# A change to a kernel

A Trainium2 kernel in raw Bass. Each change is traced through the code before it is run; then its result is given, and at the end why.

## The inputs

From the reference program:

~~~python
kernel_name = 'mk_flamingo_gated_d2_seqx_r8_c0b0f7'
~~~

The reference program's inputs, by name, type and shape:

~~~text
x: float32 [64, 64, 256]
ctx_512: float32 [64, 64, 64]
g_xattn: float32 [2]
g_ffn: float32 [2]
L0_ffn_gate_w: float32 [64, 256]
L0_ffn_gu_w: float32 [64, 128, 256]
L0_ffn_dp_w: float32 [64, 256, 64]
L0_ffn_sh_gate_w: float32 [64, 256]
L0_ffn_sh_up_w: float32 [64, 256]
L0_ffn_sh_down_w: float32 [256, 64]
L0_ffn_sh_gate1_w: float32 [1, 256]
L1_xattn_Wc: float32 [256, 256]
L1_xattn_bc: float32 [256]
L1_ffn_w_fc: float32 [1024, 256]
L1_ffn_w_proj: float32 [256, 1024]
~~~

## The kernel

This version passes the check below. Parts that the changes do not touch are left out, as marked.

~~~python
import numpy as np
import concourse.bass as bass
from concourse import mybir
ALU = mybir.AluOpType
ACT = mybir.ActivationFunctionType
AX = mybir.AxisListType
F32 = mybir.dt.float32
F16 = mybir.dt.float16
BF16 = mybir.dt.bfloat16
I32 = mybir.dt.int32
RMAX = bass.bass_isa.ReduceOp.max
P = 128
B, S, H = 64, 64, 256
C = 64
NT = B * S // P
G = 4
E, I = 64, 64
NPAIR = E // 2
CH = 512
NCH = B * S // CH
# ... lines 21 to 31 left out
HALF = (14, 18)
HT = HALF[0]
HX = max(HALF)
FROM = (0, HT, NT)
GT = 4
TILES = tuple(-(-(8 * n + E - 1) // GT) * GT for n in HALF)
TMAX = max(TILES)
NG = TILES[0] // GT
NGG = sum(TILES) // GT
# ... lines 41 to 45 left out
EPS = 1e-5
# ... lines 47 to 57 left out
NXG = 4
# ... lines 59 to 63 left out
def const_columns():
    at, out = 0, {}
    for name, width in (("ident", P), ("ones0", 8), ("ones1", 4), ("part0", 2), ("part1", 1)):
        out[name] = (at, width)
        at += width
    return out, at
def attention_table():
# ... lines 71 to 77 left out
    for layer, (nk, d) in enumerate(LAYERS):
        put(f"ones{layer}", np.arange(nk)[None, :] % 2 == (r >= S))
        rp = 2 * P // nk
        put(f"part{layer}", (r % 64 // rp == np.arange(64 // rp)[None, :]) * (r % rp < 2 * d))
    return t
def route_columns():
    at, out = 0, {}
    for name, width in (("tri", P), ("ones", P), ("ident", P), ("eid", E), ("base", E), ("upto", E), ("below", E), ("part", E)):
        out[name] = (at, width)
        at += width
    return out, at
def route_table():
# ... lines 90 to 102 left out
    put("part", (r == np.arange(E)[None, :]) / P)
    return t
def tile_columns():
    at, out = 0, {}
    for name, width in (("tix", TMAX), ("t128", TMAX), ("thr", HX), ("ebase", 1)):
        out[name] = (at, at + width)
        at += width
    return out, at
# ... lines 111 to 121 left out
def own_table():
    r, out = np.arange(P)[:, None], []
    for nk, d in LAYERS:
        out.append(np.repeat(-1.0 * (r % (2 * P // nk) - 2 * d == np.arange(2)[None, :]), S, axis=1))
# ... lines 126 to 132 left out
def inside(t):
    return not known(t) or 0 <= t < NT
def past(t, n):
    return not known(t) or t >= n
def sweep(eng, step, last, lead=4):
# ... lines 138 to 142 left out
    for t in range(NT - 4, last + 1):
# ... lines 144 to 157 left out
def flamingo_block(nc, x_in, ctx, ctxT, gates, consts, wpairs, wsmall, wshdown, wc_in, bc_in, wfc_in, wproj_in, out):
    sb = lambda name, shape, dt=F32: nc.alloc_sbuf_tensor(name, shape, dt)
# ... lines 160 to 166 left out
    KDS = sb("KDS", [P, 2 * NKD, 2 * S])
# ... lines 168 to 171 left out
    epsilon = sb("epsilon", [P, 1])
# ... lines 173 to 175 left out
    mv = sb("mv", [P, 4, 2])
    mvr, ver, rsr = sb("mvr", [P, NT, 2]), sb("ver", [P, NT, 1]), sb("rsr", [P, NT, 1])
    ve = sb("ve", [P, 4, 1])
# ... lines 179 to 198 left out
    XG = [carve([G, P]) for _ in range(NXG)]
    Q1 = [carve([G, P], F16) for _ in range(2)]
    Q2 = [carve([G, P]) for _ in range(2)]
    K16 = [carve([2, 4 * S], F16) for _ in range(2)]
# ... lines 203 to 265 left out
    W8X = ver[:, 0:8 * (HALF[1] - 16), :].rearrange("p (t k) a -> p t (k a)", k=8)
# ... lines 267 to 297 left out
    bank8 = nc.alloc_psum_tensor("bank", [P, 8 * 512], F32)
    bank = [bank8[:, n * 512:(n + 1) * 512] for n in range(8)]
# ... lines 300 to 325 left out
    d_x, d_kd, d_ctx = ([sem(f"{n}{part}") for part in range(parts)] for n, parts in (("d_x", 3), ("d_kd", 2), ("d_ctx", 3)))
    PARTS = ((0, 8), (8, 24), (24, B))
    d_wf, ve2, rs2 = sem("d_wf"), sem("ve2"), sem("rs2")
# ... lines 329 to 333 left out
    lnames = ("stats", "mv", "ve", "rs", "out")
    LNA = {n: sem("ln_" + n) for n in lnames}
    LND = {n: sem("lnd_" + n) for n in ("stats", "mv", "out")}
    names = ("t1_ready", "q_ready", "vd_set", "vd_ready", "k16_ready", "mx_ready", "mx_done", "t2_ready", "q2_ready",
# ... lines 338 to 341 left out
    STAT_BASE = [0, NT, 2 * NT, 0]
    LNS = [LNA, LNA, LNA, LND]
    xv = x_in.rearrange("(n p) h -> p n h", p=P)
    ov = out.rearrange("(n p) h -> p n h", p=P)
    def gu_view(t, at):
        return RW[:, bass.ds(2 * t, 2), at:at + KT * P].rearrange("p e (m i) -> p e m i", i=I)
    def tile_x(t):
        return x[:, bass.ds(t, 1), :].rearrange("p a h -> p (a h)") if not known(t) else x[:, t, :]
    def attention_shape(layer):
        nk, d = LAYERS[layer]
        return nk, d, nk // 2, C + nk, G * nk * S // 512, nk // 4
    def value_blocks(layer, j, half):
        nk, d = LAYERS[layer]
        return VD[j][half * S:(half + 1) * S].rearrange("p b (n h w) -> p b n h w", h=2, w=P // nk)[:, :, :, half, 0:d]
    def value_rows(layer, t, half):
        d = LAYERS[layer][1]
        return V[half * S:(half + 1) * S, bass.ds(t * 2, 2), :].rearrange("p b (n r) -> p b n r", r=2 * d)[:, :, :, half * d:(half + 1) * d]
# ... lines 359 to 361 left out
    R_ = {n: sem("r_" + n) for n in rnames}
    TABLE_DONE = 4 * NHALF + 11
    TOP = ("top", "negated", "replaced", "mask", "sum")
    INNER_STEPS = ("gate", "product", "low", "gain")
    PLACE = ("weighted", "position", "first8", "index")
    def top_at(step, t):
        return len(TOP) * t + TOP.index(step) + 1
    def inner_at(step, t):
        return len(INNER_STEPS) * t + INNER_STEPS.index(step) + 1
    def place_at(step, t):
        return len(PLACE) * t + PLACE.index(step) + 1
    mnames = ("xd", "gu", "sl", "in", "ih", "ih2", "il", "dn", "ye", "ya", "ix", "key", "key8", "wt8", "wt", "cb", "w8")
    M = {n: sem("m_" + n) for n in mnames}
    fnames = ("mxt", "mxr", "mxs", "tp_ready", "xf_ready", "am_done", "amx", "ams", "abs_ready", "c_done", "sx_ready", "u_done", "x8_ready",
              "wam", "was", "wabs", "wc_done", "wu_done", "w8_ready", "hm_done",
              "hr", "fs", "h_ready", "r_ready", "hs_ready", "hc_done", "hu_done", "h8_ready", "y_ready", "y_done")
    F = {n: sem("f_" + n) for n in fnames}
    with nc.Block() as block:
        def kd_done(t, q, layer):
            nk = LAYERS[layer][0]
            each = 16 * nk // NKD
            before = 0 if layer == 0 else 16 * LAYERS[0][0] * NT // NKD
            return before + each * (t + NKD - q) if known(t) else t * each + (before + each * (NKD - q))
        FILLS = 16 * NHALF * (NPAIR - 1)
        IX_DONE = NHALF + NT + 1
        ADDS = 8
        BIAS_FROM, BIAS_DONE = 8, 19
        def group_at(g):
            return int(g >= NG), (g - NG if g >= NG else g) * GT
        def half_of(t):
            return int(t >= HT)
# ... lines 393 to 398 stand in the diff
            sp.dma_start(x[:, 0:4, :], xv[:, 0:4, :]).then_inc(d_x[0], 16)
            for n, g in enumerate(gates):
                sp.dma_start(gate[:, 2 * n:2 * n + 2], g.rearrange("(a d) -> a d", a=1).to_broadcast([P, 2])).then_inc(d_small, 16)
            def own_rows(layer):
                nk, d = LAYERS[layer]
                a = CW + RCW + TCW + layer * 2 * S
                rp = 2 * P // nk
                for n in range(nk // 2):
                    at = slice(n * rp + 2 * d, n * rp + 2 * d + 2)
                    sp.dma_start(KDS[at], consts[at, a:a + 2 * S].unsqueeze(1).to_broadcast([2, 2 * NKD, 2 * S])).then_inc(d_own, 16)
            def keys(g, layer, first=0, last=None):
                nk, d = LAYERS[layer]
                if g >= 2:
                    sp.wait_ge(A[layer]["sc_ready"], 4 * (g - 1) * nk // 2)
                for k in range(first, last or nk):
                    at = k // 2 * (2 * P // nk) + k % 2 * d
                    sp.dma_start(KDS[at:at + d, g % 2 * 8:g % 2 * 8 + 8, k % 2 * S:(k % 2 + 1) * S],
                                 ctxT[k * d:(k + 1) * d, 8 * g * S:8 * (g + 1) * S].rearrange("c (b s) -> c b s", b=8)).then_inc(d_kd[g % 2], 16)
            def values(part, halves=(0, 1)):
                b0, b1 = PARTS[part]
                for half in halves:
                    sp.dma_start(V[half * S:(half + 1) * S, b0:b1, :], ctx[b0:b1].rearrange("b t c -> t b c")).then_inc(d_ctx[part], 16)
            sp.wait_ge(kd_zero, 1)
            own_rows(0)
            keys(0, 0)
            values(0)
            def pair(n, dst, done):
                sp.dma_start(dst[0].rearrange("p m e i -> p (m e i)"), wpairs[:, bass.ds(n, 1), 0:KT * 2 * P].rearrange("p a w -> p (a w)")).then_inc(done, 16)
                for half in range(2):
                    sp.dma_start(dst[1][half * I:(half + 1) * I], wpairs[:, bass.ds(n, 1), KT * 2 * P:PW].rearrange("(e i) a w -> i e (a w)", e=2)).then_inc(done, 16)
            for n in range(2):
# ... lines 430 to 434 left out
            def pads(n):
                e0, e1 = E * n // (NPAIR - 2), E * (n + 1) // (NPAIR - 2)
                for h in range(NHALF):
                    pad = xs[h][0:E * RS, :].rearrange("(e r) w -> r e w", r=RS)[0:P]
                    sp.dma_start(pad[:, e0:e1, :], ZERO.unsqueeze(1).to_broadcast([P, e1 - e0, XW])).then_inc(d_fill, 16)
                    if n == 0:
                        sp.dma_start(xs[h][E * RS:E * RS + P, :], ZERO).then_inc(d_fill, 16)
            for n in range(2, NPAIR):
# ... lines 443 to 449 left out
                if n in (2, 3):
                    at = slice(12 + 10 * (n - 2), 22 + 10 * (n - 2))
                    sp.dma_start(x[:, at, :], xv[:, at, :]).then_inc(d_x[2], 16)
# ... lines 453 to 498 left out
                    for t in range(2):
                        keys(t, 1)
                    sp.dma_start(bc, bc_in.rearrange("(a d) -> a d", a=1)).then_inc(d_late, 16)
            sp.wait_ge(M["cb"], ADDS * HT)
            values(0)
            sp.wait_ge(M["dn"], NGG)
            sp.dma_start(WF, wfc_in).then_inc(d_wf, 16)
            sp.dma_start(WP, wproj_in).then_inc(d_wf, 16)
            sp.dma_start(wc, wc_in).then_inc(d_late, 16)
            values(1)
            sp.wait_ge(A[1]["sc_ready"], LAYERS[1][0] // 2)
            values(2)
            for t in range(2, NT // 4):
                keys(t, 1)
            with sp.Fori(0, NCH) as c:
                for i in range(2):
                    sp.wait_ge(F["y_done"], 2 * c + i + 1)
                    stand_alone(sp, side_s)
                    sp.dma_start(ov[:, bass.ds(c * TPC + 2 * i, 2), :], YO[i].rearrange("p (a h) -> p a h", h=H)).then_inc(stored[i], 16)
            for i in range(2):
                sp.wait_ge(stored[i], 16 * NCH)
        @block.gpsimd
        def _(pool):
            pool.memset(neghalf[:, :], -0.5).then_inc(half_set, 1)
            pool.memset(epsilon[:, :], EPS).then_inc(half_set, 1)
            pool.memset(ZERO, 0.0).then_inc(half_set, 1)
            pool.wait_ge(half_set, 3)
            def rstd(t, j, layer):
                n, l = STAT_BASE[layer] + t + 1, LNS[layer]
                pool.wait_ge(l["mv"], n)
                pool.tensor_tensor(ve[:, j, :], mv[:, j, 1:2], epsilon[:, :], ALU.add).then_inc(l["ve"], 1)
# ... lines 530 to 545 stand in the diff
                hk = nk // 2
                ones = cv(f"ones{layer}")
                if layer == 0:
                    pool.wait_ge(d_small, 16 * 3)
                else:
                    pool.wait_ge(M["gu"], NGG * GT)
                for j in range(2):
                    pool.memset(VD[j].rearrange("p b w -> p (b w)"), 0.0).then_inc(a["vd_set"], 1)
                for q in range(NXG):
                    pool.memset(XG[q].rearrange("p g w -> p (g w)"), 0.0).then_inc(a["vd_set"], 1)
                pool.wait_ge(a["vd_set"], 2)
                for j in range(2):
                    for b in range(2):
                        pool.tensor_copy(VD[j][:, b, :].rearrange("p (k w) -> p k w", k=nk)[:, :, d], ones).then_inc(a["vd_set"], 1)
                def step(t, q):
                    j = q % 2
                    if layer == 0 and inside(t - 1):
                        pool.wait_ge(whi_done, 2 * t)
                        stand_alone(pool, side_v)
                        pool.tensor_tensor(gu_view(t - 1, SW), stage[1 - j][0].rearrange("p m e i -> p e m i"), gu_view(t - 1, 0), ALU.subtract).then_inc(wlo_done, 1)
                    if layer == 0 and inside(t + 3):
                        rstd(t + 3, 1 - j, 0)
                    if layer == 1 and (inside(t + 4) or inside(t - 3)):
                        deviations(t, j)
                    if layer == 0 and inside(t + 1):
                        if known(t) and t in (-1, 3, 11):
                            pool.wait_ge(d_ctx[(-1, 3, 11).index(t)], 32)
                        if past(t, 1):
                            pool.wait_ge(a["pv_ready"], t)
                            stand_alone(pool, side_v)
                        pool.tensor_tensor(VD[1 - j].rearrange("p b (n h w) -> p (b n) h w", h=2, w=P // nk)[:, :, :, 0:d],
                                           V[:, bass.ds((t + 1) * 2, 2), :].rearrange("p b (n h d) -> p (b n) h d", h=2, d=d),
                                           ones[:, 0:2].unsqueeze(1).unsqueeze(3).to_broadcast([P, 2 * npair, 2, d]), ALU.mult).then_inc(a["vd_ready"], 1)
                    if layer == 0 and inside(t - 1):
                        pool.wait_ge(wlo_done, 2 * t - 1)
                        stand_alone(pool, side_v)
                        pool.wait_ge(a["vd_ready"], min(t + 2, NT) if known(t) else t + 2)
                        stand_alone(pool, side_v)
                        pool.tensor_tensor(RW[I:P, bass.ds(2 * t - 2, 2), KT * P:SW], stage[1 - j][1][I:P],
                                           RW[I:P, bass.ds(2 * t - 2, 2), KT * P:SW], ALU.subtract).then_inc(wlo_done, 1)
                        pool.wait_ge(wlo_done, 2 * t)
                        stand_alone(pool, side_v)
                if layer == 0:
                    sweep(pool, step, LAST[layer], 12)
                else:
                    for t in range(-3, LAST[layer] + 1):
                        if t == -3:
                            deviations(t - 1, 0)
                        if t >= 1:
                            for n in range(asked(t), min(asked(t) + 2, asked(t + 1))):
                                gather(8 * HT + n)
                        step(t, t % NKD)
                        if t == -3:
                            for i in range(2):
                                pool.wait_ge(d_ys[i], 16 * len(range(i, NGG, 2)))
# ... lines 601 to 607 stand in the diff
                    pool.wait_ge(got[n % NGOT], got_count(n % NGOT, n))
                if k == 0 and t >= NSLOT:
                    pool.wait_ge(M["cb"], ADDS * (t - NSLOT + 1))
                pool.indirect_dma_start(SLOTS[half_of(t)][t % NSLOT][:, k * H:(k + 1) * H], None, ys[half_of(t)],
                                        bass.IndirectOffsetOnAxis(ap=idx[:, t, k:k + 1], axis=0)).then_inc(got[n % NGOT], 16)
            attention(0, A[0])
            pool.wait_ge(A[0]["x_done"], NT)
            def batch_deviations(t):
                n, l = STAT_BASE[1] + t + LNB, LNS[1]
                pool.wait_ge(l["mv"], n)
                pool.tensor_tensor(ver[:, t:t + LNB, :], mvr[:, t:t + LNB, 1:2], epsilon[:, :].unsqueeze(1).to_broadcast([P, LNB, 1]), ALU.add).then_inc(l["ve"], LNB)
                pool.wait_ge(l["ve"], n)
                pool.tensor_tensor(rsr[:, t:t + LNB, :], ver[:, t:t + LNB, :], neghalf[:, :].unsqueeze(1).to_broadcast([P, LNB, 1]), ALU.pow).then_inc(l["rs"], LNB)
            batch_deviations(0)
            for t in range(NT):
                if t in (1, 3, 5):
                    batch_deviations((t + 1) // 2 * LNB)
                pool.wait_ge(R_["lo"], t + 1)
                pool.wait_ge(R_["place"], place_at("index", t))
                for n in range(t * 8, t * 8 + 8):
                    if n >= NSENT:
                        pool.wait_ge(sent[n % NSENT], 16 * (n // NSENT))
                    pool.indirect_dma_start(xs[half_of(t)], bass.IndirectOffsetOnAxis(ap=at_row[:, t, n % 8:n % 8 + 1], axis=0), ROW[t % NROW], None).then_inc(sent[n % NSENT], 16)
            for i in range(NSENT):
                pool.wait_ge(sent[i], sent_count(i, NT))
            pool.wait_ge(M["wt"], 1)
            pool.memset(KDS[:, :, :].rearrange("p b t -> p (b t)"), 0.0).then_inc(kd_zero, 1)
            pool.wait_ge(M["ix"], IX_DONE)
            for i in range(2):
                pool.wait_ge(d_ys[i], 16 * len(range(i, NG, 2)))
# ... lines 638 to 640 left out
            def rounded_x(c):
# ... lines 642 to 644 left out
                pool.tensor_tensor(uu, uu, cc, ALU.add).then_inc(F["u_done"], 1)
# ... lines 646 to 651 left out
        def _(act):
# ... lines 653 to 660 left out
            def attention(layer, a):
                nk, d, npair, w, nmx, nsc = attention_shape(layer)
                act.wait_ge(a["vd_set"], 6 + NXG)
                def exps(t, j, n):
                    if past(t, 2):
                        act.wait_ge(a["pv_ready"], t - 1)
                    act.wait_ge(a["sc_ready"], t * npair + n + 1)
                    act.activation(EX[4 * j + n], bank[4 + n], ACT.Exp, scale=d ** -0.5).then_inc(a["ex_ready"], 1)
                def step(t, q):
# ... lines 670 to 673 left out
                    if inside(t):
                        for n in range(npair // 2):
# ... lines 676 to 679 left out
                    if inside(t):
                        for n in range(npair // 2, npair):
# ... lines 682 to 715 left out
            def high(t):
                act.wait_ge(LNA["out"], NT + t + 1)
# ... lines 718 to 798 left out
                    act.activation(UX[c % NCX].rearrange("p (k t) -> p k t", k=KT), XF[:, :, c * CH:(c + 1) * CH], ACT.Copy,
                                   scale=FS[:, 11:12]).then_inc(F["sx_ready"], 1)
            for c in range(NCH):
                magnitudes(c)
            act.wait_ge(F["fs"], 1)
            def squares(c, j):
                def square(f):
                    n = c * NFP + f
                    act.wait_ge(F["r_ready"], n + 1)
                    if past(c, 1) or f >= 2:
                        act.wait_ge(F["hu_done"], n - 1)
                    act.activation(HS[f % 2], R[f % 2], ACT.Square).then_inc(F["hs_ready"], 1)
                for f in range(NFP):
                    if past(c, 1) or f >= 2:
                        act.wait_ge(F["hs_ready"], c * NFP + f - 1)
                    act.wait_ge(F["h_ready"], NCH * NF // FGRP + c * NF + 2 * f + 2)
                    act.activation(R[f % 2], bank8[:, f % 2 * 2 * CH:(f % 2 + 1) * 2 * CH], ACT.Relu, scale=FS[:, 22:23]).then_inc(F["r_ready"], 1)
                    if f:
                        square(f - 1)
                square(NFP - 1)
            tiles(act, NCH, squares)
        @block.vector
        def _(dve):
            def stats(t, j, layer):
                n, l = STAT_BASE[layer] + t + 1, LNS[layer]
                dve.bn_stats(st[:, j, :], tile_x(t)).then_inc(l["stats"], 1)
                dve.wait_ge(l["stats"], n)
                stand_alone(dve, side_v)
                dve.bn_aggr(mv[:, j, :], st[:, j, :]).then_inc(l["mv"], 1)
            def batch_stats(t):
                n, l = STAT_BASE[1] + t + 1, LNS[1]
# ... lines 830 to 835 stand in the diff
                    dve.wait_ge(l["rs"], t + 1)
                dve.tensor_scalar(dst, src, mv[:, j, 0:1], rs[:, j, :], ALU.subtract, ALU.mult).then_inc(l["out"], 1)
            def biggest(dst, src, done):
                dve.tensor_reduce(dst, src, AX.X, ALU.max, apply_absolute_value=True).then_inc(done, 1)
            def spread(k, n):
                dve.wait_ge(F["mxt"], n)
                dve.tensor_reduce(FS[0:k, 4:5], TURNED[n - 1][0:k, :], AX.X, ALU.max).then_inc(F["mxr"], 1)
                dve.wait_ge(F["mxr"], n)
                dve.tensor_copy(SPREAD[0:k, :], FS[0:k, 4:5].to_broadcast([k, P])).then_inc(F["mxs"], 1)
            def weight_scales(s):
                if s == 0:
                    dve.wait_ge(d_wf, 32)
                    biggest(FS[:, 1:2], WF, F["wam"])
                elif s == 1:
                    biggest(FS[:, 2:3], WP, F["wam"])
                elif s == 2:
                    spread(2, 1)
                else:
                    dve.wait_ge(F["amx"], 1)
                    dve.tensor_scalar(FS[:, 9:11], BACK[0][:, 0:2], 1.0 / FP8_MAX, 1e-6, ALU.mult, ALU.max).then_inc(F["was"], 1)
                    dve.wait_ge(F["was"], 1)
                    dve.reciprocal(FS[:, 12:14], FS[:, 9:11]).then_inc(F["was"], 1)
                    dve.wait_ge(F["was"], 2)
                    dve.tensor_scalar(FS[:, 18:20], FS[:, 12:14], GRID, None, ALU.mult).then_inc(F["was"], 1)
            def quantise(src, inv, cc, uu, n, kind):
                dve.wait_ge(F[{"w": "wabs", "": "abs_ready"}[kind]], n + 1)
                dve.tensor_scalar(cc, cc, FLOOR, None, ALU.max).then_inc(F[kind + "c_done"], 1)
                dve.wait_ge(F[kind + "c_done"], n + 1)
                dve.scalar_tensor_tensor(uu, src, inv, cc, ALU.mult, ALU.add).then_inc(F[kind + "u_done"], 1)
            def weight_rounding(n):
                part = slice((n % 2) * 2 * CH, (n % 2 + 1) * 2 * CH)
                src = (WF, WP)[n // 2][:, part]
                dst = (WF8, WP8)[n // 2].rearrange("p k f -> p (k f)")[:, part]
                quantise(src, FS[:, 12 + n // 2:13 + n // 2], CW8[n % 2], UW8[n % 2], n, "w")
                dve.wait_ge(F["wu_done"], n + 1)
                dve.tensor_tensor(dst, UW8[n % 2], CW8[n % 2], ALU.subtract).then_inc(F["w8_ready"], 1)
            def attention(layer, a):
                nk, d, npair, w, nmx, nsc = attention_shape(layer)
                gpu, hk = G // nmx, nk // 2
                ln = 0 if layer == 0 else 2
                if layer == 0:
                    dve.memset(KDS[:, :, :].rearrange("p b t -> p (b t)"), 0.0).then_inc(kd_zero, 1)
                    dve.wait_ge(tanh_done, 1)
                    dve.wait_ge(half_set, 3)
                else:
                    dve.wait_ge(tanh_done, 1)
                dve.wait_ge(d_own, 16 * (npair if layer == 0 else 6))
                def heads(ap):
                    return ap.rearrange("p (k g d) -> p g k d", g=G, d=d)
                def maxima(t, q, u):
                    gp, r = u // 2, u % 2
                    dve.wait_ge(a["mx_ready"], t * nmx + u + 1)
                    n, rp = npair // 2, P // npair
                    dve.tensor_reduce(XG[q][:, gp * 2 * gpu:(gp + 1) * 2 * gpu, :].rearrange("p g (m w) -> p g m w", w=rp)[:, :, r * n:(r + 1) * n, 2 * d:2 * d + 2],
                                      bank[2 + r].rearrange("p (g n k t) -> p g n k t", n=n, k=2, t=S),
                                      AX.X, ALU.max).then_inc(a["mx_done"], 1)
                o = bank[1].rearrange("p (g k w) -> p g k w", g=G, k=nk)
                def inverse(t):
                    dve.wait_ge(a["ot_ready"], t + 1)
                    dve.reciprocal(RC[:, :, 0:nk], o[:, :, :, d]).then_inc(a["rc_done"], 1)
                def weighted(t, j):
                    dve.wait_ge(a["rc_done"], t + 1)
                    dve.tensor_tensor(heads(ON[j]), o[:, :, :, 0:d],
                                      RC[:, :, 0:nk].unsqueeze(3).to_broadcast([P, G, nk, d]), ALU.mult).then_inc(a["on_ready"], 1)
                def query(t, j, q):
                    norm(t, j, ln, XG[q].rearrange("p g (n w) -> p g n w", n=npair)[:, :, :, 0:2 * d].rearrange("p g n (k d) -> p g n k d", d=d),
                         tile_x(t).rearrange("p (n k g d) -> p g n k d", n=npair, g=G, d=d))
                def short_keys(t, q):
                    if past(t, 2):
                        dve.wait_ge(a["mx_ready"], (t - 1) * nmx)
                    dve.wait_ge(d_kd[q // 4], kd_done(t, q, layer))
                    stand_alone(dve, side_v)
                    for n in range(nk // 4):
                        mm = dve.tensor_scalar(K16[q % 2][:, :, n * 2 * S:(n + 1) * 2 * S], KD[q], cv(f"part{layer}")[:, n:n + 1], None, ALU.mult)
                    mm.then_inc(a["k16_ready"], 1)
                def first_step(t, q):
                    j = q % 2
                    if inside(t + 1):
                        maxima(t + 1, (q + 1) % NXG, 0)
                        maxima(t + 1, (q + 1) % NXG, 1)
                    if inside(t - 2):
                        inverse(t - 2)
                    if inside(t + 3):
                        if known(t) and t == -3:
                            dve.wait_ge(d_x[0], 16)
                        if known(t) and t == 1:
# ... lines 922 to 924 left out
                        dve.bn_stats(st[:, 1 - j, :], tile_x(t + 3)).then_inc(LNA["stats"], 1)
                    if inside(t - 2):
                        weighted(t - 2, j)
                    if inside(t + 3):
                        dve.wait_ge(LNA["stats"], t + 4)
                        stand_alone(dve, side_v)
                        dve.bn_aggr(mv[:, 1 - j, :], st[:, 1 - j, :]).then_inc(LNA["mv"], 1)
# ... lines 932 to 936 left out
                    if inside(t - 2):
                        dve.wait_ge(a["on_ready"], t - 1)
                        dve.scalar_tensor_tensor(tile_x(t - 2), ON[j], tg[:, 0:1], tile_x(t - 2), ALU.mult, ALU.add).then_inc(a["x_done"], 1)
# ... lines 940 to 944 left out
                def second_step(t, q):
# ... lines 946 to 949 left out
                    sums_within(t, 0)
                    if inside(t - 2):
                        inverse(t - 2)
                    sums_within(t, 1)
                    if inside(t - 2):
                        weighted(t - 2, j)
                    sums_within(t, 2)
                    if inside(t - 3):
                        dve.wait_ge(a["y_ready"], t - 2)
                        dve.scalar_tensor_tensor(tile_x(t - 3), bank[6][:, H:2 * H], tg[:, 1:2], tile_x(t - 3), ALU.mult, ALU.add).then_inc(a["x_done"], 1)
                    if inside(t + 2):
                        short_keys(t + 2, (q + 2) % NKD)
                    sums_within(t, 3)
                    if t + 4 >= 1 and (inside(t + 3) or inside(t - 4)):
                        dve.wait_ge(rs2, t + 4)
                    if inside(t - 4):
                        if past(t, 6):
                            dve.wait_ge(F["tp_ready"], t - 5)
                        norm(t - 4, 2 + j, 3, XD[j], tile_x(t - 4))
                    if inside(t + 3):
                        query(t + 3, 1 - j, (q + 3) % NXG)
                    if inside(t - 4):
                        dve.wait_ge(LND["out"], t - 3)
                        dve.tensor_reduce(AM[:, bass.ds(t - 4, 1)], XD[j], AX.X, ALU.max, apply_absolute_value=True).then_inc(F["am_done"], 1)
                    sums_within(t, 4)
                    if inside(t - 3):
                        dve.wait_ge(a["x_done"], t - 2)
                        stats(t - 3, 3 - j, 3)
                    sums_within(t, 5)
                    if inside(t + 4):
# ... lines 980 to 989 stand in the diff
                            weight_scales(t + 1)
                        if 2 <= t < 4:
                            weight_scales(t)
                        if 5 <= t < 9:
                            weight_rounding(t - 5)
            attention(0, A[0])
            dve.wait_ge(A[0]["x_done"], NT)
            dve.wait_ge(d_route, 16 * 2)
            dve.tensor_copy(small_h[:, :, 0:E], smf[:, :, 0:E]).then_inc(R_["small"], 1)
            dve.tensor_copy(small_h[:, :, E:E + 1], smf[:, :, E + 2 * I:E + 2 * I + 1]).then_inc(R_["small"], 1)
            dve.wait_ge(R_["small"], 2)
            dve.tensor_tensor(small_l[:, :, 0:E], smf[:, :, 0:E], small_h[:, :, 0:E], ALU.subtract).then_inc(R_["small"], 1)
            dve.tensor_tensor(small_l[:, :, E:E + 1], smf[:, :, E + 2 * I:E + 2 * I + 1], small_h[:, :, E:E + 1], ALU.subtract).then_inc(R_["small"], 1)
            dve.wait_ge(R_["split"], 1)
            dve.tensor_tensor(RW[:, E, SW:EW].rearrange("p (k w) -> p k w", k=KT), smf[:, :, E:E + 2 * I],
                              RW[:, E, 0:KT * P].rearrange("p (k w) -> p k w", k=KT), ALU.subtract).then_inc(R_["split"], 1)
            def shared_weights():
                dve.wait_ge(R_["shared"], 1)
                dve.tensor_tensor(RW[I:P, E, KT * P:SW], shared[I:P], RW[I:P, E, KT * P:SW], ALU.subtract).then_inc(R_["shared"], 1)
            def normalise(t):
                if t >= 2:
                    dve.wait_ge(R_["lo"], t - 1)
                l = LNS[1]
                dve.wait_ge(l["rs"], STAT_BASE[1] + t + 1)
                dve.tensor_scalar(XN[t % 2], tile_x(t), mvr[:, t, 0:1], rsr[:, t, :], ALU.subtract, ALU.mult).then_inc(l["out"], 1)
            def low(t):
                dve.wait_ge(R_["hi"], t + 1)
                dve.tensor_tensor(ROW[t % NROW][:, H:2 * H], XN[t % 2], ROW[t % NROW][:, 0:H], ALU.subtract).then_inc(R_["lo"], 1)
            def shared_inner(t):
                dve.wait_ge(R_["sth"], t + 1)
                dve.scalar_tensor_tensor(SGU[0:I], STH[0:I], 1.0, bank[6][0:I, 0:P], ALU.add, ALU.mult).then_inc(R_["inner"], 1)
# ... lines 1021 to 1029 left out
            def shared_gain(t):
# ... lines 1031 to 1034 left out
                dve.tensor_scalar(sg[j], th[j], 1.0, gain_scale, ALU.add, ALU.mult).then_inc(R_["inner"], 1)
            def shared_out(t):
# ... lines 1037 to 1039 left out
                dve.scalar_tensor_tensor(tile_x(t), bank[7][:, 0:H], sg[j], tile_x(t), ALU.mult, ALU.add).then_inc(R_["xadd"], 1)
            def top(t):
# ... lines 1042 to 1060 left out
                dve.tensor_tensor(SUM[1 - j], before, MK[j], ALU.add).then_inc(R_["top"], 1)
            def places(t):
# ... lines 1063 to 1069 left out
                dve.scalar_tensor_tensor(P1[:, t, :], bank[4 + j][:, 0:E], 1.0, MK[j], ALU.add, ALU.mult).then_inc(R_["place"], 1)
# ... lines 1071 to 1073 left out
                dve.tensor_scalar(at_row[:, t, :], p8[j], -1.0, None, ALU.add).then_inc(R_["place"], 1)
# ... lines 1075 to 1097 left out
            dve.tensor_reduce(ntw[0:E], GTC[0:E], AX.X, ALU.add).then_inc(R_["table"], 1)
# ... lines 1099 to 1104 left out
            dve.tensor_tensor(OFF, bank[5][:, 0:NHALF * E].rearrange("p (h e) -> p h e", h=NHALF), rcv("base").unsqueeze(1).to_broadcast([P, NHALF, E]),
# ... lines 1106 to 1116 left out
            for h in range(NHALF):
                dve.scalar_tensor_tensor(RO[0:1, h, :], bank[7][0:1, h * TMAX:(h + 1) * TMAX], -1.0, tcv("t128")[0:1], ALU.mult, ALU.add).then_inc(R_["table"], 1)
# ... lines 1119 to 1121 left out
            dve.scalar_tensor_tensor(RO[0:1], est, float(RS), RO[0:1], ALU.mult, ALU.add).then_inc(R_["table"], 1)
            dve.wait_ge(R_["table"], 4 * NHALF + 10)
            dve.tensor_scalar(TAB[0:1, :, 1, :], RO[0:1], float(E * RS), None, ALU.min).then_inc(R_["table"], 1)
            def own_places(h):
                own = P1[:, FROM[h]:FROM[h + 1], :]
                dve.scalar_tensor_tensor(own, OFF[:, h:h + 1, :].to_broadcast([P, HALF[h], E]), float(P), own, ALU.mult, ALU.add).then_inc(M["ix"], 1)
# ... lines 1128 to 1130 left out
            def own_index():
                dve.wait_ge(M["ix"], NHALF + NT)
                dve.wait_ge(d_fill, FILLS)
                dve.tensor_scalar(idx[:, :, :], P8, -1.0, None, ALU.add).then_inc(M["ix"], 1)
            def keys_of(n):
# ... lines 1136 to 1139 left out
                dve.scalar_tensor_tensor(EB, u, 0.0, rcv("eid").unsqueeze(1).to_broadcast([P, 2, E]), ALU.is_gt, ALU.mult).then_inc(M["key"], 1)
                dve.wait_ge(M["key"], k + 1)
                dve.scalar_tensor_tensor(KA, u, 0.125, EB, ALU.mult, ALU.add).then_inc(M["key"], 1)
# ... lines 1143 to 1149 left out
                dve.scalar_tensor_tensor(KB, KB, 2.0 ** 17, EB, ALU.mult, ALU.add).then_inc(M["key"], 1)
# ... lines 1151 to 1177 left out
            def shares(n):
                step = 2 ** 23 + 2 ** 22
                if n == 0:
                    dve.wait_ge(M["key8"], NT // 2)
                    dve.tensor_scalar(flat(W8), flat(K8A), float(step), None, ALU.add).then_inc(M["wt8"], 1)
# ... lines 1183 to 1188 left out
                if n == 2:
                    dve.wait_ge(M["wt8"], 4)
                    dve.scalar_tensor_tensor(flat(K8A), flat(K8B), 2.0 ** -17, flat(K8A), ALU.mult, ALU.add).then_inc(M["wt8"], 1)
                    dve.wait_ge(M["wt8"], 5)
                    dve.tensor_reduce(SUW, K8A, AX.X, ALU.add).then_inc(M["wt8"], 1)
                if n == 3:
# ... lines 1195 to 1199 left out
                    dve.tensor_tensor(W8, K8A, SUW.unsqueeze(2).to_broadcast([P, NT, 8]), ALU.mult).then_inc(M["wt"], 1)
# ... lines 1201 to 1203 left out
                if g < NHALF:
                    own_places(g)
                elif g < NHALF + 8:
                    for t in range(4 * (g - NHALF), 4 * (g - NHALF) + 4):
                        own_first8(t)
                elif g == NHALF + 8:
                    own_index()
                elif NHALF + 9 <= g < NHALF + 9 + NT:
                    n = g - NHALF - 9
                    (keys_of, keys_first8)[n % 2](n // 2)
                elif NHALF + 9 + NT <= g < NHALF + 11 + NT:
                    for n in range(2):
                        shares(2 * (g - NHALF - 9 - NT) + n)
                elif g == NHALF + 11 + NT:
                    dve.wait_ge(M["wt"], 1)
                    dve.tensor_copy(W8L, W8[:, HT:HT + 16, :]).then_inc(M["w8"], 1)
                    dve.tensor_copy(W8X, W8[:, HT + 16:NT, :]).then_inc(M["w8"], 1)
            def combine(m):
                t, n = m // ADDS, m % ADDS
                w = (W8[:, t, :] if t < HT else W8L[:, t - HT, :] if t < HT + 16 else W8X[:, t - HT - 16, :])
                rows = SLOTS[half_of(t)][t % NSLOT].rearrange("p (k h) -> p k h", k=8)
                if n == 0:
                    got_all(dve, t)
                    if t == HT:
                        dve.wait_ge(M["w8"], 2)
                else:
                    dve.wait_ge(M["cb"], m)
                dve.scalar_tensor_tensor(tile_x(t), rows[:, n, :], w[:, n:n + 1], tile_x(t), ALU.mult, ALU.add).then_inc(M["cb"], 1)
            def sums_beside(g, part):
                first, last = (min(max((4 * (g - NG - 8) + part + z) * HT * ADDS // (4 * (NGG - NG - 8)), 0), HT * ADDS) for z in range(2))
                for m in range(first, last):
# ... lines 1235 to 1241 stand in the diff
                dve.wait_ge(R_["tp"], NT + 2 * g + 2)
                if g >= 2:
                    dve.wait_ge(M["gu"], (g - 1) * GT)
                dve.tensor_copy(XTP[g % 2][:, 2:4], tpm[1]).then_inc(M["xd"], 1)
            turned_rows(0)
            for j in range(2):
                dve.memset(IL[j][I:P].rearrange("p q t -> p (q t)"), 0.0).then_inc(il_zero, 1)
            for g in range(NGG + 1):
                j = g % 2
                if g + 1 < NGG:
                    turned_rows(g + 1)
                sums_beside(g, 0)
                if g < NGG:
                    dve.wait_ge(M["gu"], (g + 1) * GT)
                    dve.wait_ge(M["sl"], g + 1)
                    if g >= 2:
                        dve.wait_ge(M["ih"], g - 1)
                        dve.wait_ge(M["il"], g - 1)
                    dve.tensor_tensor(IN[j], gub[j][I:P, :], SL[j], ALU.mult).then_inc(M["in"], 1)
                sums_beside(g, 1)
                if g >= 1:
                    i = g - 1
                    dve.wait_ge(M["dn"], i + 1)
                    if i >= 2:
                        dve.wait_ge(d_ys[i % 2], 16 * (i // 2))
                    dve.tensor_copy(YS[i % 2][:, 0:2, :], yb[i % 2][0]).then_inc(M["ye"], 1)
                sums_beside(g, 2)
                if g < NGG:
                    dve.wait_ge(M["ih"], g + 1)
                    if g >= 2:
# ... lines 1272 to 1298 left out
            def largest(c, half):
                n = 2 * c + half
                dve.wait_ge(F["h_ready"], n + 1)
                dve.tensor_reduce(HM[:, n:n + 1], bank8[:, half * FGRP * CH:(half + 1) * FGRP * CH], AX.X, ALU.max).then_inc(F["hm_done"], 1)
# ... lines 1303 to 1310 left out
            dve.tensor_reduce(FS[:, 6:7], HM[:, :], AX.X, ALU.max).then_inc(F["hr"], 1)
# ... lines 1312 to 1339 left out
            def finish(c, j):
                for i in range(2):
# ... lines 1342 to 1344 left out
                    dve.scalar_tensor_tensor(YO[i], bank[4 + 2 * j + i][:, :], FS[:, 23:24],
                                             x[:, bass.ds(c * TPC + 2 * i, 2), :].rearrange("p a h -> p (a h)"),
                                             ALU.mult, ALU.add).then_inc(F["y_done"], 1)
# ... lines 1348 to 1350 left out
        def _(pe):
# ... lines 1352 to 1356 left out
            def attention(layer, a):
                nk, d, npair, w, nmx, nsc = attention_shape(layer)
                gpu, hk = G // nmx, nk // 2
                if layer == 0:
                    pe.wait_ge(d_small, 16 * 3)
                ln = STAT_BASE[0 if layer == 0 else 2]
                def maxima(t, j, gp):
                    if past(t, 1) or gp >= 1:
                        pe.wait_ge(a["mx_done"], t * nmx + 2 * gp)
                    stand_alone(pe, side_p)
                    last = [None, None]
                    for g in range(2 * gpu):
                        for b in range(2):
                            for r in range(2):
                                rows = slice(r * 64, (r + 1) * 64)
                                last[r] = pe.matmul(bank[2 + r][b * S:(b + 1) * S, g * hk * S:(g + 1) * hk * S],
                                                    Q1[j][rows, gp * 2 * gpu + g, b * S:(b + 1) * S], K16[j][rows, b, 0:hk * S],
                                                    start=True, stop=True)
                    for mm in last:
                        mm.then_inc(a["mx_ready"], 1)
                def scores(t, q):
                    if past(t, 1):
                        pe.wait_ge(a["ex_ready"], t * npair)
                    rp = P // npair
                    for b in range(2):
                        for n in range(npair):
                            rows = slice(n * rp, (n + 1) * rp)
                            mm = pe.matmul(bank[4 + n][:, b * 256:(b + 1) * 256], KD[q][rows, b, :], Q2[q % 2][rows, :, b * S:(b + 1) * S],
# ... lines 1385 to 1387 left out
                def values(t, j):
                    pe.wait_ge(a["vd_ready"], (layer + 1) * (t + 1))
                    pe.wait_ge(a["ex_ready"], (t + 1) * npair)
                    if past(t, 1):
                        pe.wait_ge(a["on_ready"], t)
                    cg = P // npair
                    for b in range(2):
                        for n in range(npair):
# ... lines 1396 to 1398 left out
                def step(t, q):
# ... lines 1400 to 1413 left out
                    if inside(t + 1):
                        for gp in range(1, nmx // 2):
                            maxima(t + 1, 1 - j, gp)
                    if inside(t + 2):
                        pe.wait_ge(LNA["out"], ln + t + 3)
                        if past(t, -1):
                            pe.wait_ge(a["q2_ready"], min(t + 1, NT) if known(t) else t + 1)
                        for g in range(G):
                            mm = pe.transpose(bank[0][:, g * P:(g + 1) * P], XG[(q + 2) % NXG][:, g, :], ident)
# ... lines 1423 to 1425 left out
                    if inside(t + 1):
                        pe.wait_ge(a["mx_done"], (t + 2) * nmx)
                        pe.wait_ge(a["q_ready"], min(t + 3, NT) if known(t) else t + 3)
                        for g in range(G):
                            mm = pe.transpose(bank[0][:, g * P:(g + 1) * P], XG[(q + 1) % NXG][:, g, :], ident)
# ... lines 1431 to 1442 left out
                    if inside(t - 2) and layer == 1:
# ... lines 1444 to 1447 left out
                        pe.matmul(bank[6][:, H:2 * H], one16[0:BK].to_broadcast([BK, P]), BROW, start=True, stop=False)
# ... lines 1449 to 1451 left out
                    if layer == 1 and inside(t - 4):
                        pe.wait_ge(LND["out"], t - 3)
# ... lines 1454 to 1458 left out
                pe.wait_ge(d_own, 16 * (npair if layer == 0 else 6))
# ... lines 1460 to 1526 left out
            for h in range(NHALF):
                o = bank[5][:, h * E:(h + 1) * E]
                pe.matmul(o, ntf[0:E, h:h + 1].to_broadcast([E, P]), rcv("below")[0:E, :], start=True, stop=False)
                mm = pe.matmul(o, padf[0:E, h:h + 1].to_broadcast([E, P]), rcv("part")[0:E, :], start=False, stop=True)
# ... lines 1531 to 1604 left out
            def hidden(c, f, at):
                for k in range(KT):
                    mm = pe.matmul(bank[at][:, :], WF8[:, k, f * P:(f + 1) * P], X8[:, k, bass.ds(c * CH, CH)],
# ... lines 1608 to 1654 left out
def kernel(**inputs):
# ... lines 1656 to 1665 left out
    arrays = {
        "x": a["x"].reshape(B * S, H),
        "ctx": ctx,
        "ctxT": ctx.transpose(2, 0, 1).reshape(C, B * S),
# ... lines 1670 to 1686 left out
    out = nc.dram_tensor("out", (B * S, H), F32, kind="ExternalOutput").ap()
# ... lines 1688 to 1690 left out
    return r.results[0]["out"].reshape(B, S, H)
~~~

## The check

Each version is built for the chip and then run in the instruction-level simulator with its race detector on. The run must end, and the outputs must be finite and agree with the reference within bounds. A version can fail by a data race, a semaphore race, a deadlock, NaN or inf, wrong values, a read of memory that it has not written, or a refusal by the build. The simulator fills memory that was never written with NaN and refuses most reads of bytes that still belong to an earlier tile. The race detector takes semaphore waits and drains, with what follows from them, as order. Queue order serves between TensorE's matmuls and transposes, except in the row-tile case below; on another engine it does not order a compute instruction's write after an earlier compute instruction's read, whatever the distance. It also counts as data races, when nothing orders them, two engines on one PSUM bank and 32-partition quadrant, reads included; two matmuls from different row tiles of one tiling mode into one bank and quadrant; and two Pool instructions in which different Q7 cores both read or both write the same 16 partitions, the cores being counted from each operand's start partition. A wait on an engine's compute instruction covers its earlier compute instructions. Most reads of SBUF or PSUM bytes last written under another tensor's name are refused, padding included.

## Change 1, to the kernel above

~~~diff
--- before.py
+++ after.py
@@ -393,6 +393,9 @@
         def got_all(eng, tile):
             for i in range(NGOT):
                 eng.wait_ge(got[i], got_count(i, 8 * (tile + 1)))
+        def columns_of(t, j):
+            a, z = (j if inside(t + 4) else 3 - j), (3 - j if inside(t - 3) else j)
+            return slice(min(a, z), max(a, z) + 1, abs(z - a) or 1), 1 + (a != z)
         @block.sync
         def _(sp):
             sp.dma_start(cst[:, :], consts[:, 0:CW]).then_inc(d_small, 16)
@@ -530,16 +533,8 @@
                 pool.wait_ge(l["ve"], n)
                 pool.tensor_tensor(rs[:, j, :], ve[:, j, :], neghalf[:, :], ALU.pow).then_inc(l["rs"], 1)
             def deviations(t, j):
-                n = t + 5
-                if inside(t + 4):
-                    pool.wait_ge(LNA["mv"], STAT_BASE[2] + t + 5)
-                if inside(t - 3):
-                    pool.wait_ge(LND["mv"], t - 2)
-                a, z = (j if inside(t + 4) else 3 - j), (3 - j if inside(t - 3) else j)
-                at = slice(min(a, z), max(a, z) + 1, abs(z - a) or 1)
-                k = 1 + (a != z)
-                pool.tensor_tensor(ve[:, at, :], mv[:, at, 1:2], epsilon[:, :].unsqueeze(1).to_broadcast([P, k, 1]), ALU.add).then_inc(ve2, 1)
-                pool.wait_ge(ve2, n)
+                at, k = columns_of(t, j)
+                pool.wait_ge(ve2, t + 5)
                 pool.tensor_tensor(rs[:, at, :], ve[:, at, :], neghalf[:, :].unsqueeze(1).to_broadcast([P, k, 1]), ALU.pow).then_inc(rs2, 1)
             def attention(layer, a):
                 nk, d, npair, w, nmx, _ = attention_shape(layer)
@@ -601,7 +596,7 @@
                         for n in range(asked(t) + (2 if t >= 1 else 0), asked(t + 1)):
                             gather(8 * HT + n)
             def asked(t):
-                return max(2 * (t + 3), 0) if t < 0 else min(7 + (8 * HALF[1] - 7) * t // 25, 8 * HALF[1])
+                return 0 if t < -2 else min(8 + ADDS * HALF[1] * (t + 1) // 29, ADDS * HALF[1])
             def gather(n):
                 t, k = n // 8, n % 8
                 if n >= NGOT:
@@ -830,6 +825,13 @@
                 dve.bn_stats(st[:, t % 4, :], tile_x(t)).then_inc(l["stats"], 1)
                 dve.wait_ge(l["stats"], n)
                 dve.bn_aggr(mvr[:, t, :], st[:, t % 4, :]).then_inc(l["mv"], 1)
+            def widened(t, j):
+                if inside(t + 4):
+                    dve.wait_ge(LNA["mv"], STAT_BASE[2] + t + 5)
+                if inside(t - 3):
+                    dve.wait_ge(LND["mv"], t - 2)
+                at, k = columns_of(t, j)
+                dve.tensor_scalar(ve[:, at, :], mv[:, at, 1:2], EPS, None, ALU.add).then_inc(ve2, 1)
             def norm(t, j, layer, dst, src):
                 l = LNS[layer]
                 if layer == 0:
@@ -980,10 +982,13 @@
                         if t + 4 >= HT:
                             dve.wait_ge(M["cb"], ADDS * (t + 5))
                         stats(t + 4, j, ln)
+                    if inside(t + 4) or inside(t - 3):
+                        widened(t, j)
                 if layer == 0:
                     sweep(dve, first_step, LAST[layer], 12)
                 else:
                     stats(0, 0, ln)
+                    widened(-4, 0)
                     for t in range(-3, LAST[layer] + 1):
                         second_step(t, t % NKD)
                         if -1 <= t < 1:
@@ -1235,7 +1240,7 @@
                     combine(m)
             SUM_PARTS = 6
             def sums_within(t, part):
-                first, last = (min(max((SUM_PARTS * (t - 1) + part + z) * HALF[1] * ADDS // (SUM_PARTS * 27), 0), HALF[1] * ADDS) for z in range(2))
+                first, last = (min(max((SUM_PARTS * (t + 1) + part + z) * HALF[1] * ADDS // (SUM_PARTS * 29), 0), HALF[1] * ADDS) for z in range(2))
                 for m in range(first, last):
                     combine(HT * ADDS + m)
             def turned_rows(g):
~~~

### Trace

1. The hunks in order:
 - `columns_of(t, j)` is a new helper. It returns the slice of columns of `mv`, `ve` and `rs` and their count.
 - Pool's `deviations` loses the add into `ve`, with its `LNA["mv"]`/`LND["mv"]` waits. It keeps the wait on `ve2` and the pow into `rs`, which increments `rs2`.
 - `asked(t)`, the count of second-half gathers issued before Pool's iteration t, gets a new formula.
 - DVE gets `widened(t, j)`: it waits on mv, then `tensor_scalar` writes `ve` and increments `ve2`.
 - `second_step` calls `widened` at its end, and `widened(-4, 0)` runs before the loop.
 - `sums_within` moves from (t-1) over 27 to (t+1) over 29.

2. `columns_of` against the removed lines: the expressions for a, z, the slice and k are identical. At t = 10, j = q % 2 = 0: a = 0, z = 3, slice(0, 4, 3), k = 2. At t = -4: `inside(0)` holds and `inside(-7)` does not, so a = z = 0, slice(0, 1, 1), k = 1. The helper is defined at block level, in scope for both engines.

3. Is the new operand legal? `ve[:, at, :]` and `mv[:, at, 1:2]` are fp32 in SBUF, both [P, k, 1]; the immediate EPS is fp32, as the Trainium skill's VectorE page says immediates are. One tensor input means no two-quadrant question. Legal.

4. Counts on `ve2`: `widened(-4)` brings 1, `widened(t)` brings t+5. Pool waits `ve2, t + 5` in `deviations(t)`. Both sides use `inside(t + 4) or inside(t - 3)`, true from t = -4 to 34, one call each. The counts match.

5. Can DVE's write of `ve` overrun Pool's pow read? Columns j and 3-j are reused two steps later. In step t DVE has passed `dve.wait_ge(rs2, t + 4)`, and `rs2` = t+4 means `deviations(t-1)` is complete, hence also `deviations(t-2)`. At t = -3 the wait is for 1, given by `deviations(-4)`. That line closes it.

6. Does DVE's `mv` write now follow its own earlier read without order? `widened(t-2)` reads column j and `stats(t+4, j)` writes it in step t. The same rs2 wait of t+4 implies Pool saw `ve2` at t+4, set by `widened(t-1)`, which covers `widened(t-2)`. The wait lies before both `stats` calls of the step. Ordered. `norm` reads of `mv` in step t-1 precede `widened(t-1)` on DVE and are covered the same way.

7. Pool's write of `rs` in `deviations(t+1)` against DVE's reads in step t (`query`, `norm(t - 4, ...)`): Pool waits for `ve2` = t+6 from `widened(t+1)`, later on DVE than those reads. Ordered. Layer 0's use of `ve` ended before `A[0]["x_done"]` reached NT, with DVE having consumed every rs of that layer.

8. The gathers. With HALF[1] = 18 and ADDS = 8, the total is 144. Let L(n) = 144n // 29. Then asked(t) = 8 + L(t+1) for t >= -2: asked(-3) = 0, asked(-2) = 8 + (-144 // 29) = 8 - 5 = 3, asked(-1) = 8, asked(0) = 12, asked(1) = 17. Pool's iteration t does, in order: for t >= 1 only, up to two gathers from asked(t); then `step(t, ...)`, which in layer 1 is only `deviations(t, j)`; then the rest up to asked(t+1).

9. So what has Pool issued while it stands in `deviations(t)`? For t <= 0 exactly asked(t) gathers; for t >= 1, min(asked(t) + 2, asked(t+1)). It leaves that wait only when DVE issues and finishes `widened(t)`, which comes after all six `sums_within(t, ...)` of step t. Every gather needed by step t's sums must therefore lie within that count.

10. Need on the DVE side: part p of step t runs m from (6(t+1)+p)*144 // 174 to (6(t+1)+p+1)*144 // 174. At m % 8 == 0, `combine` does `got_all(dve, t)`, which waits for `got_count(i, 8 * (tile + 1))` on all got semaphores, that is all eight gathers of the tile. The body of `got_count` is left out; its use in `gather` and `got_all` is as the count for gathers below its second argument.

11. Step t = -1: m from 0 to 4*... L(1) = 4, so m = 0..3, tile HT, needs gathers 0..7. Issued: asked(-1) = 8. Enough, with nothing to spare.

12. Step t = 0: the range ends at L(2) = 288 // 29 = 9, so m = 4..8. Part 4: first = 10*144 // 174 = 1440 // 174 = 8, last = 11*144 // 174 = 1584 // 174 = 9. So `combine(HT*8 + 8)` runs in part 4: tile HT+1, n = 0, and `got_all` needs gathers 8..15 of the second half, 16 in all. Issued: asked(0) = 12, namely 0..11. The pre-step gathers need `t >= 1`, so none are added at t = 0.

13. Could anything still release it? Pool in iteration 0 waits `ve2` >= 5. Values from -4, -3, -2, -1 give 4; the fifth is `widened(0)`, behind part 4 on DVE's own queue. Gathers 12..16 come after that wait in Pool's program. DVE waits for 12..15, Pool waits for DVE: a closed cycle. Lines 638-640 sit before layer 1 and are left out; the loop itself issues every second-half gather from 0, so no earlier issue of 12..15 is to be expected there.

14. Would the former formulas have met this? Former asked(1) = 7 + 137 // 25 = 12 and former step 0 ran no sums; step 1 ended at 144 // 27 = 5, needing 8 of 14 issued. Step 2 ended at 10, needing 16 of 19. So the old margins held, and the old mv wait stood in the same place. The new one is also short later: t = 5 ends at L(7) = 34, needs 40, while asked(5) + 2 = 37 + 2 = 39.

15. Weighing: the move of the add to DVE is ordered throughout by `rs2` and `ve2`. The retimed sums outrun the gathers at t = 0, independent of timing, since the waits are in program order on both engines. Forecast: Pool and DVE stop on each other in step 0 of the second attention, a hang.

Verdict before the run: it deadlocks (chance of passing: 4 in 100).

### Result

The version deadlocked.

~~~text
DeadlockException: Deadlock detected!
simulate(): machine quiescent with 9 timeline(s) still parked — deadlock:
  Core 0: PL waits for DVE, DVE waits for PL.
  The program has branches, so an instruction said to be still to come may never run.
  Core 0: PL is stuck at I-6084 (TensorTensor, kernel.py:538): ve2 (Sem128) is 4 and must be >= 5. DVE I-14312 (TensorScalarPtr, kernel.py:834) would add 1, but comes 6 instructions after I-14304, where DVE is stuck; 34 more instructions would add to it.
  Core 0: DVE is stuck at I-14304 (EventSemaphore, just before kernel.py:1236): sent0 (Sem111) is 1232 and must be >= 1248. PL I-6092 (DMACopy, kernel.py:606) would add 16, but comes 4 instructions after I-6084, where PL is stuck; 26 more instructions would add to it.
  Core 0: ACT is stuck at I-9178 (TensorCopy, kernel.py:684): t2_ready1 (Sem171) is 2 and must be >= 3. PE I-36040 (Matmult, kernel.py:1435) would add 1, but comes 4 instructions after I-36036, where PE is stuck; 13 more instructions would add to it.
  Core 0: PE is stuck at I-36036 (EventSemaphore, just before kernel.py:1435): mx_done1 (Sem170) is 4 and must be >= 6. DVE I-14315 (TensorReduce, kernel.py:891) would add 1, but comes 8 instructions after I-14304, where DVE is stuck; 59 more instructions would add to it.
  Core 0: SP is stuck at I-3669 (DMACopy, kernel.py:418)
~~~

## Trying a fix

Steps 12 and 13 found this fault. PL stands at line 538 with `ve2` 4 of 5; DVE stands before line 1236 with `sent0` 1232 of 1248. The gather at line 606 follows `deviations(0)`, while `widened(0)` follows DVE's wait. `asked` must cover whole tiles at every step, including step 14's t = 5.

~~~diff
--- before.py
+++ after.py
@@ -597,5 +597,5 @@
                             gather(8 * HT + n)
             def asked(t):
-                return 0 if t < -2 else min(8 + ADDS * HALF[1] * (t + 1) // 29, ADDS * HALF[1])
+                return 0 if t < -2 else min(7 + ADDS * HALF[1] * (t + 2) // 29, ADDS * HALF[1])
             def gather(n):
                 t, k = n // 8, n % 8
~~~

Step t's sums end at E = 144(t+2)//29 and need E rounded up to a multiple of 8, at most E + 7, which `asked(t)` now supplies: 16 at t = 0, 41 at t = 5. The risk is an early gather stopping on `M["cb"]`. The old schedule already required two slots; with two, the gathers before `deviations(t)` need at most E sums, all before `widened(t)`. Left-out memory sharing among the slots remains a smaller risk. Chance of passing: 85 in 100.

The patched version passed the check.

The run confirms that the larger quota removes the deadlock and that no second fault hid behind it in the simulator; the patched version was not run on a chip. It cures the fault: 16 gathers are issued before `deviations(0)`, exactly the need, and the change stays whole. Issuing gathers earlier gives up some slack in slot reuse. Starting `sums_within` later would be another place to mend. `NSLOT` is left out, and its bound was inferred from the former schedule.

## Why change 1 failed

Each engine's wait stood, in its own program, ahead of what the other engine needed, so no timing could release the pair. The rule comes from the code: Pool's gathers before `deviations(t)` must cover, in whole tiles, all that the sums ahead of `widened(t)` read. Before the change the later start of `sums_within` protected these lines. The Trainium skill's page on debugging hangs lists unsatisfiable semaphore waits as a cause, so a chip would hang too (not run).

The trace in hindsight. Steps 12 and 13 decided it, and both hold. The second shortage, in step 14, recounts correctly but was not reached. The patched version lacks it: 43 gathers are issued before `deviations(5)`, 41 from `asked(5)` and two more. Step 10 rested on the left-out `got_count`, step 13 on the left-out lines before the loop; the message bears both out at this point. The order arguments of steps 5 to 7 are consistent with the pass of the patched version, which keeps `widened`.

To carry over. When a consumer's schedule is moved earlier, count for each step what the producer has issued before its own wait on that step, rounding the need up to whole tiles where the consumer waits for a whole tile.
